# Attention-weight transposes moved from TensorE/PSUM to 32x32 VectorE transposes, with the split weights stored back in the adjacency ring and a fourth score bank

A Trainium2 kernel in raw Bass, reviewed for correctness before it was run.

## The reference

~~~python
import numpy as np
import jax
import jax.numpy as jnp
def _softmax(x, axis=-1):
    return jax.nn.softmax(x, axis=axis)
def _gelu(x):
    return jax.nn.gelu(x, approximate=True)
def _silu(x):
    return jax.nn.silu(x)
def _sigmoid(x):
    return jax.nn.sigmoid(x)
def _layernorm(x, axis=-1, eps=1e-5):
    m = jnp.mean(x, axis=axis, keepdims=True)
    v = jnp.var(x, axis=axis, keepdims=True)
    return (x - m) / jnp.sqrt(v + eps)
def _scatter_add(tgt, idx, src, axis=0):
    return tgt.at[idx].add(src)
def _segment_sum(src, seg, n):
    return jax.ops.segment_sum(src, seg, n)
kernel_name = 'mk_adj_resnorm_d2_adj_512_681569'
def setup_inputs(seed: int = 0):
    np.random.seed(seed)
    _w = jnp.asarray
    def _rec_inputs():
        import jax
        import jax.numpy as jnp
        _gk = jax.random.key(seed)
        x = -0.0002928 + 1 * jax.random.normal(jax.random.fold_in(_gk, 1), (4096, 512), jnp.float32)
        _a = jax.random.bernoulli(jax.random.fold_in(_gk, 2), 0.00195312, (4096, 4096))
        _a = jnp.logical_or(_a, jnp.swapaxes(_a, -1, -2))
        _a = jnp.logical_or(_a, jnp.eye(4096, dtype=bool))
        _af = _a.astype(jnp.float32)
        _af = _af * jax.random.uniform(jax.random.fold_in(_gk, 3), (4096, 4096), jnp.float32, 0.05, 5.41998)
        adj = _af
        return x, adj
    x, adj = _rec_inputs()
    def _L0_gnn_setup():
        import jax, jax.numpy as jnp
        import numpy as np
        N = 8192
        D = 512
        key = jax.random.key(seed)
        ks = jax.random.split(key, 6)
        s = 1.0 / np.sqrt(D)
        return {'x': jax.random.normal(ks[0], (N, D), jnp.float32), 'spatial_encoding': jax.random.normal(ks[1], (N, N), jnp.float32), 'edge_encoding': jax.random.normal(ks[2], (N, N), jnp.float32), 'Wq': jax.random.normal(ks[3], (D, D), jnp.float32) * s, 'bq': jnp.zeros((D,), jnp.float32), 'Wk': jax.random.normal(ks[4], (D, D), jnp.float32) * s, 'bk': jnp.zeros((D,), jnp.float32), 'Wv': jax.random.normal(ks[5], (D, D), jnp.float32) * s, 'bv': jnp.zeros((D,), jnp.float32)}
    _L0_gnn_all = _L0_gnn_setup()
    _L0_gnn_in = {k: v for k, v in _L0_gnn_all.items() if k in ('Wq', 'bq', 'Wk', 'bk', 'Wv', 'bv', )}
    del _L0_gnn_all
    def _L1_gnn_setup():
        import jax, jax.numpy as jnp
        import numpy as np
        NEG_INF = -10000000000.0
        LEAKY_ALPHA = 0.2
        key = jax.random.key(seed)
        k1, k2, k3, k4, k5 = jax.random.split(key, 5)
        N, F, H, D = (4096, 512, 8, 64)
        X = jax.random.normal(k1, (N, F), dtype=jnp.float32)
        A = jax.random.randint(k2, (N, N), 0, 2).astype(jnp.float32)
        W = jax.random.normal(k3, (H, F, D), dtype=jnp.float32) * (1.0 / np.sqrt(F))
        b = jnp.zeros((H, D), dtype=jnp.float32)
        a_self = jax.random.normal(k4, (H, D), dtype=jnp.float32) * (1.0 / np.sqrt(D))
        a_neigh = jax.random.normal(k5, (H, D), dtype=jnp.float32) * (1.0 / np.sqrt(D))
        return {'X': X, 'A': A, 'W': W, 'b': b, 'a_self': a_self, 'a_neigh': a_neigh}
    _L1_gnn_all = _L1_gnn_setup()
    _L1_gnn_in = {k: v for k, v in _L1_gnn_all.items() if k in ('W', 'b', 'a_self', 'a_neigh', )}
    del _L1_gnn_all
    return {
        "x": x,
        "adj": adj,
        "L0_gnn_Wq": _L0_gnn_in["Wq"],
        "L0_gnn_bq": _L0_gnn_in["bq"],
        "L0_gnn_Wk": _L0_gnn_in["Wk"],
        "L0_gnn_bk": _L0_gnn_in["bk"],
        "L0_gnn_Wv": _L0_gnn_in["Wv"],
        "L0_gnn_bv": _L0_gnn_in["bv"],
        "L1_gnn_W": _L1_gnn_in["W"],
        "L1_gnn_b": _L1_gnn_in["b"],
        "L1_gnn_a_self": _L1_gnn_in["a_self"],
        "L1_gnn_a_neigh": _L1_gnn_in["a_neigh"],
    }
def reference(x, adj, L0_gnn_Wq, L0_gnn_bq, L0_gnn_Wk, L0_gnn_bk, L0_gnn_Wv, L0_gnn_bv, L1_gnn_W, L1_gnn_b, L1_gnn_a_self, L1_gnn_a_neigh):
    import jax
    import jax.numpy as jnp
    def _L0_gnn_ref(x, spatial_encoding, edge_encoding, Wq, bq, Wk, bk, Wv, bv):
        import jax, jax.numpy as jnp
        import numpy as np
        N = 8192
        D = 512
        q = x @ Wq.T + bq
        k = x @ Wk.T + bk
        v = x @ Wv.T + bv
        scale = 1.0 / jnp.sqrt(jnp.asarray(q.shape[-1], q.dtype))
        a = q @ k.T * scale + spatial_encoding + edge_encoding
        attn = jax.nn.softmax(a, axis=-1)
        return attn @ v
    def _L1_gnn_ref(X, A, W, b, a_self, a_neigh):
        import jax, jax.numpy as jnp
        import numpy as np
        NEG_INF = -10000000000.0
        LEAKY_ALPHA = 0.2
        feats = jnp.einsum('nf,hfd->hnd', X, W)
        e_self = jnp.einsum('hnd,hd->hn', feats, a_self)
        e_neigh = jnp.einsum('hnd,hd->hn', feats, a_neigh)
        dense = e_self[:, :, None] + e_neigh[:, None, :]
        dense = jnp.where(dense >= 0, dense, LEAKY_ALPHA * dense)
        mask = NEG_INF * (1.0 - A)
        dense = dense + mask[None, :, :]
        attn = jax.nn.softmax(dense, axis=-1)
        out = jnp.einsum('hnm,hmd->hnd', attn, feats) + b[:, None, :]
        H, N, D = out.shape
        out = jnp.transpose(out, (1, 0, 2)).reshape(N, H * D)
        return jax.nn.relu(out)
    x = _layernorm(x + _L0_gnn_ref(x, adj, adj, L0_gnn_Wq, L0_gnn_bq, L0_gnn_Wk, L0_gnn_bk, L0_gnn_Wv, L0_gnn_bv), axis=-1)
    x = _layernorm(x + _L1_gnn_ref(x, adj, L1_gnn_W, L1_gnn_b, L1_gnn_a_self, L1_gnn_a_neigh), axis=-1)
    return x
_drawn_inputs = setup_inputs
def setup_inputs(seed=0):
    import zlib
    import numpy as np
    out = dict(_drawn_inputs(seed))
    spreads = {'L0_gnn_bq': (0.0, 0.1),
     'L0_gnn_bk': (0.0, 0.1),
     'L0_gnn_bv': (0.0, 0.1),
     'L1_gnn_b': (0.0, 0.1)}
    factors = {}
    for name, (base, spread) in spreads.items():
        noise = np.random.default_rng([zlib.crc32(name.encode()), seed]).standard_normal(out[name].shape)
        drawn = base * np.exp(spread * noise) if base else spread * noise
        out[name] = jnp.asarray(drawn.astype(out[name].dtype))
    for name, factor in factors.items():
        out[name] = (out[name] * factor).astype(out[name].dtype)
    return out
~~~

## The kernel before

This version passed the check below.

Parts that the change does not touch are left out, as marked.

~~~python
from contextlib import ExitStack
import concourse.bass as bass
from concourse import mybir
ALU = mybir.AluOpType
ACT = mybir.ActivationFunctionType
AX = mybir.AxisListType
F32 = mybir.dt.float32
F16 = mybir.dt.float16
U32 = mybir.dt.uint32
P = 128
LN2 = 0.6931471805599453
def adj_resnorm_kernel(nc, x, adj, wq, bq, wk, wv, bv, w1, b1, a_self, a_neigh, out):
    N, D = x.shape
    H, _, DH = w1.shape
    NT = N // P
    KC = D // P
    CH = 512
    NCH = N // CH
    JB = CH // P
    NG = NT // JB
    NQ = 4
    QW = N // NQ
    SLOTS = 3
    assert D == 512 and N % CH == 0 and H * DH == D and NT % 3 == 2 and NG % 2 == 0
    W_UP = 32.0
    XT_UP = 0.125
    Y_UP = 8.0
    XV_UP = 32.0
    X1_UP = 8.0
    B_UP = 16.0
    P_LOG2 = 14
    HALF_SCALE = 0.5 / float(D) ** 0.5
    NEG_INF = -1.0e10
    EPS = 1.0e-5
    ctx = ExitStack()
    with ctx:
        def sb(name, shape, dt):
            return ctx.enter_context(nc.sbuf_tensor(name, shape, dt))
        def sem(name):
            return ctx.enter_context(nc.semaphore(name))
        def dram(name, shape, dt):
            return nc.dram_tensor(name, shape, dt, kind="Internal").ap()
        xT = sb("xT", [P, 2, KC, N], F16)
        xv = sb("xv", [P, 2, NT, D], F16)
        ring = sb("ring", [P, SLOTS, N], F32)
        wvT = sb("wvT", [P, 2, KC, D], F16)
        w1s = sb("w1s", [P, 2, KC, D], F16)
        yq = sb("yq", [P, 2, KC, P], F16)
        pT = sb("pT", [P, 2, 2, CH], F16)
        post = sb("post", [P, D], F32)
        res = sb("res", [P, D], F32)
        postT = sb("postT", [P, 2, KC, P], F16)
        brow = sb("brow", [P, D], F16)
        sel_v = sb("sel_v", [P, P], F16)
        sel_b = sb("sel_b", [P, P], F16)
        ident = sb("ident", [P, P], F32)
        top2 = sb("top2", [P, NT, 2], F32)
        pick = sb("pick", [P, NT], U32)
        cand = sb("cand", [P, NQ, 8], F32)
        cidx = sb("cidx", [P, NQ, 8], U32)
        gidx = sb("gidx", [P, NQ, 8], F32)
        offs = sb("offs", [P, NQ, 8], F32)
        top8 = sb("top8", [P, 8], F32)
        pickf = sb("pickf", [P, 1], F32)
# ... lines 65 to 76 left out
        shift = sb("shift", [P, 1], F32)
        sums = sb("sums", [P, NQ], F32)
        rsum = sb("rsum", [P, 1], F32)
        rinv = sb("rinv", [P, 1], F32)
        stats = sb("stats", [P, 6], F32)
        mv = sb("mv", [P, 2], F32)
        ve = sb("ve", [P, 1], F32)
        rstd = sb("rstd", [P, 1], F32)
        flag = sb("flag", [1, 1], U32)
        wf = ring[:, 0, :].rearrange("p (a c n) -> p a c n", a=2, c=KC)
        m16 = ring[:, 1, 0:N // 2].bitcast(F16).rearrange("p (a c n) -> p a c n", a=2, c=KC)
        xs = [ring[:, 1, N // 2:N].rearrange("p (j n) -> p j n", j=JB),
              ring[:, 2, 0:N // 2].rearrange("p (j n) -> p j n", j=JB)]
        w16 = ring[:, 2, :].bitcast(F16).rearrange("p (w a c n) -> p w a c n", w=2, a=2, c=KC)
        ybuf = ring[:, 2, N // 2:N].bitcast(F16).rearrange("p (j a c n) -> p j a c n", j=JB, a=2, c=KC)
        wvf = xv[:, 0, 24:32, :].bitcast(F32).rearrange("p (c b) n -> p c (b n)", c=KC)
        w1f = xv[:, 1, 24:32, :].bitcast(F32).rearrange("p (c b) n -> p c (b n)", c=KC)
        prod = [xv[:, a, 16:24, :].bitcast(F32).rearrange("p (c b) n -> p c (b n)", c=KC) for a in range(2)]
        ab = [pT[:, s, :, :].bitcast(F32).rearrange("p a n -> p (a n)") for s in range(2)]
        yf = [res, post]
        usq = top2[:, :, :].rearrange("p t k -> p (t k)")[:, 0:KC * 2 * H]
        brf = yq[:, :, :, :].bitcast(F32).rearrange("p a c n -> p (a c n)")
        brh = postT[:, 0, :, :].rearrange("p c n -> p (c n)")
        brl = postT[:, 1, :, :].rearrange("p c n -> p (c n)")
        S = [ctx.enter_context(nc.psum_tensor(f"S{k}", [P, CH], F32)) for k in range(3)]
        PT = [ctx.enter_context(nc.psum_tensor(f"PT{k}", [P, CH], F32)) for k in range(2)]
        O = ctx.enter_context(nc.psum_tensor("O", [P, CH], F32))
        T = ctx.enter_context(nc.psum_tensor("T", [P, CH], F32))
        VF = ctx.enter_context(nc.psum_tensor("VF", [P, CH], F32))
        y_d = dram("y_scratch", [N, 2 * KC * P], F16)
        x1_d = dram("x1_scratch", [N, D], F32)
        f_d = dram("feats_scratch", [N, D], F32)
        wqk_in = [sem(f"wqk_in{o}") for o in range(KC)]
        bq_in, bq_hi, bq_lo, csum_set = map(sem, ("bq_in", "bq_hi", "bq_lo", "csum_set"))
        wv_in, w1_in, small_in, a_in = map(sem, ("wv_in", "w1_in", "small_in", "a_in"))
        xs_in = [sem("xs_in0"), sem("xs_in1")]
        const_set, brf_zero = sem("const_set"), sem("brf_zero")
        sel_set = sem("sel_set")
        ident_zero, ident_set = sem("ident_zero"), sem("ident_set")
# ... lines 116 to 141 left out
        NE = NT // JB
# ... lines 143 to 181 left out
        block = ctx.enter_context(nc.Block())
        def run_steps(eng, step, rounds, first=2):
            for s in range(first):
                step(s, s)
# ... lines 186 to 210 left out
        def _(sp):
# ... lines 212 to 229 left out
            for kc in range(KC):
                sp.dma_start(w1f[:, kc, :].rearrange("p (h d) -> p h d", h=H),
                             w1[:, kc * P:(kc + 1) * P, :].rearrange("h p d -> p h d")).then_inc(w1_in, 16)
            sp.wait_ge(m_ready, KC)
            load_x(1, 1)
# ... lines 235 to 246 left out
            sp.wait_ge(w_lo, KC)
            sp.dma_start(ring[:, 0, :], adj[0:P, :]).then_inc(adj_in, 16)
            with sp.Fori(1, NG // 2 - 1) as i:
                for k in range(2):
# ... lines 251 to 258 left out
            sp.wait_ge(y_out, 16 * NG)
            sp.wait_ge(yp_ready, KC * NG)
            sp.wait_ge(xv_hi, NG)
            sp.wait_ge(xv_lo, NG)
            sp.wait_ge(adj_in, 16)
            sp.dma_start(ring[:, 1, :], adj[P:2 * P, :]).then_inc(adj_in, 16)
            def step(s, c):
                if 1 <= c < NT - 1:
                    if c >= 2:
                        sp.wait_ge(pt_ready, (s - 1) * NCH)
                    sp.wait_ge(adj_in, s * 16 + 16)
                    sp.dma_start(ring[:, (c + 1) % SLOTS, :], adj[bass.ds((s + 1) * P, P), :]
                                 ).then_inc(adj_in, 16)
                if c >= 2:
                    sp.wait_ge(x1_set, s - 1)
                    sp.dma_start(x1_d[bass.ds((s - 2) * P, P), :], res[:, :]).then_inc(x1_out, 16)
                if c < NT - 1 and c != 1:
                    sp.wait_ge(s_ready, (s + 1) * NCH)
                    sp.dma_start(yq_flat, y_d[bass.ds((s + 1 + (c == 0)) * P, P), :]).then_inc(y_in, 16)
# ... lines 278 to 284 left out
                if c >= 2:
                    sp.wait_ge(f_set, s - 1)
                    sp.dma_start(f_d[bass.ds((s - 2) * P, P), :], post[:, :]).then_inc(f_out, 16)
                if c == NT:
                    sp.wait_ge(s_ready, NT * NCH)
# ... lines 290 to 329 left out
        def _(pool):
            pool.memset(brf[:, :], 0.0).then_inc(brf_zero, 1)
            pool.memset(ident[:, :], 0.0).then_inc(ident_zero, 1)
            pool.wait_ge(ident_zero, 1)
            pool.affine_select(out=ident[:, :], in_=ident[:, :], compare_op=ALU.not_equal, fill=1.0,
# ... lines 335 to 338 left out
            for q in range(NQ):
                last = pool.memset(offs[:, q, :], float(q * QW))
            last.then_inc(const_set, 1)
            pool.wait_ge(w1_in, 16 * KC)
            pool.wait_ge(a_in, 32)
            for k in range(2):
                for kc in range(KC):
                    pool.tensor_tensor(prod[k][:, kc, :], w1f[:, kc, :], ab[k], ALU.mult).then_inc(prod_set, 1)
            def step(s, c):
                if c >= 2:
# ... lines 349 to 371 left out
        def _(pe):
            Y = [S[0], S[1], S[2], VF]
            X = [PT[0], PT[1], O, T]
            def split_product(psum, sta, mov, n, first=True, last=True):
                for k in range(n):
                    for a, b in ((0, 0), (0, 1), (1, 0)):
# ... lines 378 to 380 left out
            for o in range(KC):
                pe.wait_ge(w_lo, o + 1)
                for ic in range(KC):
# ... lines 384 to 386 left out
                    if o == KC - 1:
                        mm.then_inc(m_ready, 1)
            pe.wait_ge(bq_lo, 1)
            for jc in range(KC):
                for o in range(KC):
                    for a in range(2):
                        mm = pe.matmul(T[:, 2 * jc:2 * jc + 2], w16[:, 1, a, o, jc * P:(jc + 1) * P], bq16[:, o, :],
                                       start=(o + a == 0), stop=(o == KC - 1 and a == 1))
            mm.then_inc(c_ready, 1)
            pe.wait_ge(ident_set, 1)
            def transposed(g, c):
                pe.wait_ge(xs_in[c % 2], (g - c % 2) * 8 + 16)
                for kc in range(KC):
                    if c >= 1:
                        pe.wait_ge(xt_lo, g * KC + (kc + 1 - KC))
                    if c == 1:
                        pe.wait_ge(wvT_lo, kc + 1)
                    if c == 0 and kc == KC - 1:
                        pe.wait_ge(csum_set, 1)
                    for j in range(JB):
                        mm = pe.transpose(X[kc][:, j * P:(j + 1) * P], xs[c % 2][:, j, kc * P:(kc + 1) * P],
                                          ident[:, :])
                    mm.then_inc(xt_ready, 1)
            def queries(g, c, jcs):
                pe.wait_ge(xt_lo, g * KC + KC)
                if c == 0:
                    pe.wait_ge(m_lo, KC)
                for jc in jcs:
                    if c >= 1:
                        pe.wait_ge(y_hi, g * KC + (jc + 1 - KC))
                    split_product(Y[jc][:, :], lambda a, k: m16[:, a, k, jc * P:(jc + 1) * P],
                                  lambda b, k: xT[:, b, k, bass.ds(g * CH, CH)], KC).then_inc(yp_ready, 1)
            def between(n):
                if n == 0:
                    pe.wait_ge(wv_in, 16)
                    for ic in range(KC):
                        for o in range(KC):
                            mm = pe.transpose(X[ic][:, o * P:(o + 1) * P], wvf[:, o, ic * P:(ic + 1) * P], ident[:, :])
                        mm.then_inc(wvT_ready, 1)
            run_groups(pe, transposed, queries, between)
            def scores(s, c, k):
                if k == 0:
                    pe.wait_ge(y_in, s * 16 + 16)
                    if c == 0:
                        pe.wait_ge(y_hi, KC * NG)
                n = c * NCH + k
                if n >= 3:
                    pe.wait_ge(s_used, s * NCH + (k - 2))
                tile_queries = postT if c == 1 else yq
                split_product(S[n % 3][:, :], lambda a, kc: tile_queries[:, a, kc, :],
                              lambda b, kc: xT[:, b, kc, k * CH:(k + 1) * CH], KC).then_inc(s_ready, 1)
            def transpose_exponentials(t, c, g):
                pe.wait_ge(p_ready, t * NQ + (g // 2 + 1))
                if c * NCH + g >= 2:
                    pe.wait_ge(pt_lo, t * NCH + (g - 1))
                for j in range(JB):
                    m = (g * JB + j) * P
                    mm = pe.transpose(PT[g % 2][:, j * P:(j + 1) * P], ring[:, c % SLOTS, m:m + P], ident[:, :])
                mm.then_inc(pt_ready, 1)
            def values(t, c, g):
                pe.wait_ge(pt_lo, t * NCH + (g + 1))
                if g == 0 and c >= 1:
                    pe.wait_ge(ctx_set, t)
                split_product(O[:, :], lambda a, j: pT[:, g % 2, a, j * P:(j + 1) * P],
                              lambda b, j: xv[:, b, g * JB + j, :], JB, g == 0, g == NCH - 1).then_inc(pv_done, 1)
            def transpose_ctx(t):
                pe.wait_ge(ctx_set, t + 1)
                for kc in range(KC):
                    mm = pe.transpose(T[:, kc * P:(kc + 1) * P], post[:, kc * P:(kc + 1) * P], ident[:, :])
                mm.then_inc(ctxT_ready, 1)
            def project_values(t, c):
                pe.wait_ge(ctxT_lo, t + 1)
                if c >= 1:
                    pe.wait_ge(f_set, t)
                pe.matmul(VF[:, :], sel_v[:, :], brow[:, :], start=True, stop=False)
                split_product(VF[:, :], lambda a, k: postT[:, a, k, :], lambda b, k: wvT[:, b, k, :], KC, False
                              ).then_inc(v_ready, 1)
            def transpose_x1(t):
                pe.wait_ge(x1_set, t + 1)
                for kc in range(KC):
                    mm = pe.transpose(T[:, kc * P:(kc + 1) * P], res[:, kc * P:(kc + 1) * P], ident[:, :])
                mm.then_inc(x1T_ready, 1)
            def feats(t):
                pe.wait_ge(x1T_lo, t + 1)
                pe.matmul(VF[:, :], sel_b[:, :], brow[:, :], start=True, stop=False)
                split_product(VF[:, :], lambda a, k: postT[:, a, k, :], lambda b, k: w1s[:, b, k, :], KC, False
                              ).then_inc(f_ready, 1)
            def step(s, c):
                score, value, follow = c < NT, 1 <= c <= NT, c >= 2
                for k in range(NCH):
                    if score:
                        scores(s, c, k)
                    if follow and k == 1:
                        transpose_ctx(s - 2)
                    if follow and k == 3:
                        project_values(s - 2, c - 2)
                    if follow and k == 6:
                        transpose_x1(s - 2)
                    if value and k in (4, 5):
                        transpose_exponentials(s - 1, c - 1, k - 4)
                for g in range(NCH):
                    if value and g + 2 < NCH:
                        transpose_exponentials(s - 1, c - 1, g + 2)
                    if value:
                        values(s - 1, c - 1, g)
                    if follow and g == 1:
                        feats(s - 2)
                if c == NT:
                    pe.wait_ge(s_used, NT * NCH)
                    pe.wait_ge(onesq_set, 1)
                    pe.matmul(S[1][:, 0:1], onesq, usum[:, :], start=True, stop=True).then_inc(usum_ready, 1)
            pe.wait_ge(br_set, 1)
# ... lines 499 to 503 left out
            def general():
                with pe.Fori(0, NT) as t:
                    pe.wait_ge(gx_in, t * 16 + 16)
                    pe.wait_ge(gT_copied, t + 1)
                    for kc in range(KC):
                        mm = pe.transpose(T[:, kc * P:(kc + 1) * P], res[:, kc * P:(kc + 1) * P], ident[:, :])
                    mm.then_inc(gT_ready, 1)
                    pe.wait_ge(gT_copied, t + 2)
                    pe.wait_ge(ge_copied, t * 2 + 1)
# ... lines 513 to 515 left out
                    for kc in range(KC):
                        mm = pe.matmul(S[1][:, 0:H], g_xT[:, kc * P:(kc + 1) * P], u[:, kc, 0:H],
                                       start=(kc == 0), stop=(kc == KC - 1))
                    mm.then_inc(ge_ready, 1)
                pe.wait_ge(gf_in, 16)
                with pe.Fori(0, H) as h:
                    with pe.Fori(0, NT) as t:
                        n = h * NT + t
                        pe.wait_ge(g_exp, n + 1)
                        for g in range(NCH):
                            pe.wait_ge(g_pc, n * NCH + max(g - 1, 0) + 1)
                            for j in range(JB):
                                m = (g * JB + j) * P
                                mm = pe.transpose(PT[g % 2][:, j * P:(j + 1) * P], g_z[:, m:m + P], ident[:, :])
                            mm.then_inc(g_tr, 1)
                            pe.wait_ge(g_pc, n * NCH + (g + 1) + 1)
                            if g == 0:
                                pe.wait_ge(g_o, n + 1)
                            for j in range(JB):
                                mm = pe.matmul(O[:, 0:DH], g_p[g % 2][:, j * P:(j + 1) * P],
                                               g_feats[:, g * JB + j, bass.ds(h * DH, DH)],
                                               start=(g == 0 and j == 0), stop=(g == NCH - 1 and j == JB - 1))
                            mm.then_inc(g_mm, 1)
            if_general(pe, general, (gT_ready, ge_ready, g_tr, g_mm))
        @block.scalar
        def _(act):
            Y = [S[0], S[1], S[2], VF]
            X = [PT[0], PT[1], O, T]
            def scaled(dst, src, scale):
                return nc.scalar.activation(dst, src, ACT.Copy, scale=scale)
            for o in range(KC):
                act.wait_ge(wqk_in[o], 32)
                scaled(w16[:, :, 0, o, :], wf[:, :, o, :], W_UP).then_inc(w_hi, 1)
            act.wait_ge(bq_in, 16)
            scaled(bq16[:, :, 0], bqc[:, :], B_UP).then_inc(bq_hi, 1)
            for ic in range(KC):
                act.wait_ge(m_ready, ic + 1)
                scaled(m16[:, 0, ic, :], Y[ic][:, :], 1.0 / W_UP).then_inc(m_hi, 1)
            def transposed(g, c):
                for kc in range(KC):
                    act.wait_ge(xt_ready, g * KC + (kc + 1))
                    scaled(xT[:, 0, kc, bass.ds(g * CH, CH)], X[kc][:, :], XT_UP).then_inc(xt_hi, 1)
                act.wait_ge(xs_in[c % 2], (g - c % 2) * 8 + 16)
                scaled(xv[:, 0, bass.ds(g * JB, JB), :], xs[c % 2], XV_UP).then_inc(xv_hi, 1)
            def queries(g, c, jcs):
                for jc in jcs:
# ... lines 562 to 566 left out
                    nc.scalar.activation(yf[jc % 2][:, :], Y[jc][:, :], ACT.Identity, bias=c8[:, jc:jc + 1],
                                         scale=HALF_SCALE * Y_UP / (W_UP * XT_UP)).then_inc(y_f, 1)
                    if jc == 0:
                        if c >= 1:
# ... lines 571 to 573 left out
                    nc.scalar.activation(ybuf[:, :, 0, jc, :], Y[jc][:, :].rearrange("p (j n) -> p j n", j=JB),
                                         ACT.Identity, bias=c8[:, jc:jc + 1],
                                         scale=HALF_SCALE * Y_UP / (W_UP * XT_UP)).then_inc(y_hi, 1)
            def between(n):
                if n == 0:
                    for ic in range(KC):
                        act.wait_ge(wvT_ready, ic + 1)
                        scaled(wvT[:, 0, ic, :], X[ic][:, :], W_UP).then_inc(wvT_hi, 1)
                if n == 1:
                    act.wait_ge(w1_in, 16 * KC)
                    scaled(w1s[:, 0], w1f, W_UP).then_inc(w1_hi, 1)
                if n == 3:
                    act.wait_ge(w1_lo, 1)
                    act.wait_ge(u_set, 2)
            run_groups(act, transposed, queries, between)
            def exponentials(s, c, q):
                if q == 0:
                    act.wait_ge(shift_set, s + 1)
                    if c >= 1:
                        act.wait_ge(rsum_set, s)
                row = ring[:, c % SLOTS, q * QW:(q + 1) * QW]
                nc.scalar.activation(row, row, ACT.Exp, bias=shift[:, :], scale=2.0,
                                     accum_out=sums[:, q:q + 1]).then_inc(p_ready, 1)
            def exponentials_hi(t, c, g):
                act.wait_ge(pt_ready, t * NCH + (g + 1))
                if c * NCH + g >= 2:
                    act.wait_ge(pv_done, t * NCH + (g - 1))
                scaled(pT[:, g % 2, 0, :], PT[g % 2][:, :], 1.0).then_inc(pt_hi, 1)
            def step(s, c):
                score, value, follow = c < NT, 1 <= c <= NT, c >= 2
                if follow:
                    act.wait_ge(ctxT_ready, s - 1)
                    if c >= 3:
                        act.wait_ge(f_ready, s - 2)
                    scaled(postT[:, 0].rearrange("p c n -> p (c n)"), T[:, :], 1.0).then_inc(ctxT_hi, 1)
                if value:
                    for g in range(2):
                        exponentials_hi(s - 1, c - 1, g)
                if follow:
                    act.wait_ge(x1T_ready, s - 1)
                    scaled(postT[:, 0].rearrange("p c n -> p (c n)"), T[:, :], X1_UP).then_inc(x1T_hi, 1)
                for g in range(2, NCH):
                    if score and g - 2 < NQ:
                        exponentials(s, c, g - 2)
                    if value:
                        exponentials_hi(s - 1, c - 1, g)
                    if follow and g == 4:
                        act.wait_ge(f_ready, s - 1)
                        scaled(post[:, :], VF[:, :], 1.0 / (W_UP * X1_UP)).then_inc(f_set, 1)
                if value:
                    act.wait_ge(pv_done, s * NCH)
                    act.wait_ge(rinv_set, s)
                    if c >= 2:
                        act.wait_ge(f_out, s * 16 - 16)
                    nc.scalar.activation(post[:, :], O[:, :], ACT.Identity, scale=rinv[:, :]).then_inc(ctx_set, 1)
            run_steps(act, step, NT // 3)
            def normalise(e):
                act.wait_ge(e_rstd, e + 1)
                for t in range(e * JB, (e + 1) * JB):
                    nc.scalar.activation(got[:, t, :], got[:, t, :], ACT.Identity, bias=e_nm[:, t:t + 1],
                                         scale=e_r[:, t:t + 1]).then_inc(e_out, 1)
            for e in range(NE):
                tiles = slice(e * JB, (e + 1) * JB)
# ... lines 637 to 641 left out
            def general():
                with act.Fori(0, NT) as t:
                    act.wait_ge(gT_ready, t + 2)
                    act.wait_ge(ge_ready, t + 1)
                    scaled(g_xT, T[:, :], 1.0).then_inc(gT_copied, 1)
                with act.Fori(0, H) as h:
                    with act.Fori(0, NT) as t:
# ... lines 649 to 652 left out
                        for g in range(NCH):
                            act.wait_ge(g_tr, n * NCH + (g + 1) + 1)
                            act.wait_ge(g_mm, n * NCH + max(g - 1, 0) + 1)
                            scaled(g_p[g % 2], PT[g % 2][:, :], 1.0).then_inc(g_pc, 1)
            if_general(act, general, (gT_copied, g_pc))
        @block.vector
        def _(dve):
            Y = [S[0], S[1], S[2], VF]
            X = [PT[0], PT[1], O, T]
            def lo_part(dst, src, scale, hi):
                return dve.scalar_tensor_tensor(out=dst, in0=src, scalar=scale, in1=hi, op0=ALU.mult,
                                                op1=ALU.subtract)
            dve.memset(sel_v[0:64, :], W_UP * XV_UP / B_UP)
            dve.memset(sel_v[64:P, :], 0.0)
            dve.memset(sel_b[0:64, :], 0.0)
            dve.memset(sel_b[64:P, :], W_UP * X1_UP / B_UP).then_inc(sel_set, 1)
            def wait_apart(semaphore, value):
                dve.wait_ge(semaphore, value)
                dve.nop(nofuse=True)
            for o in range(KC):
                dve.wait_ge(w_hi, o + 1)
                lo_part(w16[:, :, 1, o, :], wf[:, :, o, :], W_UP, w16[:, :, 0, o, :]).then_inc(w_lo, 1)
            dve.wait_ge(bq_hi, 1)
            lo_part(bq16[:, :, 1], bqc[:, :], B_UP, bq16[:, :, 0]).then_inc(bq_lo, 1)
            for ic in range(KC):
                dve.wait_ge(m_hi, ic + 1)
                lo_part(m16[:, 1, ic, :], Y[ic][:, :], 1.0 / W_UP, m16[:, 0, ic, :]).then_inc(m_lo, 1)
            dve.wait_ge(c_ready, 1)
            dve.tensor_reduce(csum[:, :], T[:, 0:2 * KC].rearrange("p (c b) -> p c b", b=2), AX.X, ALU.add
# ... lines 682 to 685 left out
            def between(n):
                if n == 0:
                    for ic in range(KC):
                        dve.wait_ge(wvT_hi, ic + 1)
                        lo_part(wvT[:, 1, ic, :], X[ic][:, :], W_UP, wvT[:, 0, ic, :]).then_inc(wvT_lo, 1)
                if n == 1:
                    dve.wait_ge(small_in, 16 * 4)
# ... lines 693 to 696 left out
                    for k in range(4):
                        last = dve.tensor_copy(brow[32 * k:32 * k + 32, :], (brl if k % 2 else brh)[32 * k:32 * k + 32, :])
                    last.then_inc(br_set, 1)
                if n == 2:
                    dve.wait_ge(w1_hi, 1)
                    lo_part(w1s[:, 1], w1f, W_UP, w1s[:, 0]).then_inc(w1_lo, 1)
                if n in (2, 3):
                    k = n - 2
# ... lines 705 to 721 left out
            def transposed(g, c):
                for kc in range(KC):
                    dve.wait_ge(xt_hi, g * KC + (kc + 1))
                    cols = bass.ds(g * CH, CH)
                    lo_part(xT[:, 1, kc, cols], X[kc][:, :], XT_UP, xT[:, 0, kc, cols]).then_inc(xt_lo, 1)
                dve.wait_ge(xv_hi, g + 1)
                tiles = bass.ds(g * JB, JB)
                lo_part(xv[:, 1, tiles, :].rearrange("p t n -> p (t n)"), xs[c % 2].rearrange("p t n -> p (t n)"),
                        XV_UP, xv[:, 0, tiles, :].rearrange("p t n -> p (t n)")).then_inc(xv_lo, 1)
            def queries(g, c, jcs):
                for jc in jcs:
                    dve.wait_ge(y_hi, g * KC + (jc + 1))
                    src = yf[jc % 2][:, :].rearrange("p (j n) -> p j n", j=JB)
                    dve.tensor_tensor(ybuf[:, :, 1, jc, :], src, ybuf[:, :, 0, jc, :], ALU.subtract).then_inc(y_lo, 1)
            def scan(t, c, q):
                if q == 0:
                    wait_apart(adj_in, t * 16 + 16)
                part = ring[:, c % SLOTS, q * QW:(q + 1) * QW]
                dve.max(cand[:, q, :], part).then_inc(cand_set, 1)
                wait_apart(cand_set, t * NQ + (q + 1))
                dve.max_index(cidx[:, q, :], cand[:, q, :], part).then_inc(cidx_set, 1)
            def scan_row(t):
                cf = cand[:, :, :].rearrange("p q k -> p (q k)")
                gf = gidx[:, :, :].rearrange("p q k -> p (q k)")
                wait_apart(cand_set, t * NQ + NQ)
                dve.max(top8[:, :], cf).then_inc(top_set, 1)
                dve.wait_ge(cidx_set, t * NQ + NQ)
                dve.tensor_tensor(gf, cidx[:, :, :].rearrange("p q k -> p (q k)"),
                                  offs[:, :, :].rearrange("p q k -> p (q k)"), ALU.add).then_inc(gidx_set, 1)
                dve.wait_ge(top_set, t + 1)
                dve.wait_ge(gidx_set, t + 1)
                dve.scalar_tensor_tensor(out=gf, in0=cf, scalar=top8[:, 0:1], in1=gf, op0=ALU.is_equal,
                                         op1=ALU.mult, accum_out=pickf[:, :]).then_inc(pickf_set, 1)
                dve.tensor_copy(top2[:, bass.ds(t, 1), :].rearrange("p t k -> p (t k)"), top8[:, 0:2]
                                ).then_inc(scan_set, 1)
                dve.wait_ge(pickf_set, t + 1)
                dve.tensor_scalar(pick[:, bass.ds(t, 1)], pickf[:, :], float(N - 1), None, ALU.min
                                  ).then_inc(scan_set, 1)
            def scan_beside(c, k):
                if c == 0 and 3 <= k < 3 + NQ:
                    scan(1, 1, k - 3)
                if c == 0 and k == 3 + NQ:
                    scan_row(1)
            def logits(s, c, k):
                if k == 0:
                    dve.wait_ge(cidx_set, s * NQ + NQ)
                wait_apart(s_ready, s * NCH + (k + 1))
                part = ring[:, c % SLOTS, k * CH:(k + 1) * CH]
                dve.tensor_tensor_reduce(out=part, in0=S[(c * NCH + k) % 3][:, :], in1=part, scale=1.0,
                                         scalar=-3.0e38, op0=ALU.add, op1=ALU.max,
                                         accum_out=cmax[:, k:k + 1]).then_inc(s_used, 1)
                scan_beside(c, k)
            def step(s, c):
                score, value, follow = c < NT, 1 <= c <= NT, c >= 2
                if score:
                    logits(s, c, 0)
                if value:
                    dve.wait_ge(p_ready, s * NQ)
                    dve.tensor_reduce(rsum[:, :], sums[:, :], AX.X, ALU.add).then_inc(rsum_set, 1)
                if score:
                    logits(s, c, 1)
                if value:
                    dve.wait_ge(rsum_set, s)
                    if c >= 2:
                        dve.wait_ge(ctx_set, s - 1)
                    dve.reciprocal(rinv[:, :], rsum[:, :]).then_inc(rinv_set, 1)
                if follow:
                    dve.wait_ge(ctxT_hi, s - 1)
                    lo_part(postT[:, 1].rearrange("p c n -> p (c n)"), T[:, :], 1.0,
                            postT[:, 0].rearrange("p c n -> p (c n)")).then_inc(ctxT_lo, 1)
                if score:
                    logits(s, c, 2)
                    logits(s, c, 3)
                if follow:
                    dve.wait_ge(v_ready, s - 1)
                    dve.wait_ge(res_in, s * 16 - 16)
                    dve.scalar_tensor_tensor(out=res[:, :], in0=VF[:, :], scalar=1.0 / (W_UP * XV_UP), in1=res[:, :],
                                             op0=ALU.mult, op1=ALU.add).then_inc(h_set, 1)
                    dve.wait_ge(h_set, s - 1)
                    dve.bn_stats(stats[:, :], res[:, :]).then_inc(stats_set, 1)
                    wait_apart(stats_set, s - 1)
                    dve.bn_aggr(mv[:, :], stats[:, :]).then_inc(mv_set, 1)
                if score:
                    logits(s, c, 4)
                if value:
                    exponentials_lo(s - 1, 0)
                if follow:
                    dve.wait_ge(rstd_set, s - 1)
                    dve.tensor_scalar(res[:, :], res[:, :], mv[:, 0:1], rstd[:, :], ALU.subtract, ALU.mult
                                      ).then_inc(x1_set, 1)
                if score:
                    logits(s, c, 5)
                if value:
                    exponentials_lo(s - 1, 1)
                if score:
                    logits(s, c, 6)
                if follow:
                    dve.wait_ge(x1T_hi, s - 1)
                    lo_part(postT[:, 1].rearrange("p c n -> p (c n)"), T[:, :], X1_UP,
                            postT[:, 0].rearrange("p c n -> p (c n)")).then_inc(x1T_lo, 1)
                if score:
                    logits(s, c, 7)
                    dve.wait_ge(s_used, (s + 1) * NCH)
                    dve.tensor_reduce(rmax[:, :], cmax[:, :], AX.X, ALU.max).then_inc(rmax_set, 1)
                    dve.wait_ge(rmax_set, s + 1)
                    if c >= 1:
                        dve.wait_ge(p_ready, s * NQ)
                    dve.tensor_scalar(shift[:, :], rmax[:, :], -2.0, P_LOG2 * LN2, ALU.mult, ALU.add
                                      ).then_inc(shift_set, 1)
                for g in range(2, NCH):
                    if value:
                        exponentials_lo(s - 1, g)
                    if 1 <= c < NT - 1 and g - 2 < NQ:
                        scan(s + 1, c + 1, g - 2)
                    if 1 <= c < NT - 1 and g - 2 == NQ:
                        scan_row(s + 1)
            def exponentials_lo(t, g):
                dve.wait_ge(pt_hi, t * NCH + (g + 1))
                dve.tensor_tensor(pT[:, g % 2, 1, :], PT[g % 2][:, :], pT[:, g % 2, 0, :], ALU.subtract
                                  ).then_inc(pt_lo, 1)
            def prove_single():
                t2 = top2[:, :, :].rearrange("p t k -> p (t k)")
                mask, mag = okw[:, 64:128], okw[:, 128:192]
                by_row = mask.rearrange("p (t k) -> p t k", k=2)
                need, gap = okw[:, 192:224], okw[:, 224:256]
                steps = [0]
                def then(ins):
                    steps[0] += 1
# ... lines 850 to 953 left out
_INS = ["x", "adj", "L0_gnn_Wq", "L0_gnn_bq", "L0_gnn_Wk", "L0_gnn_Wv", "L0_gnn_bv", "L1_gnn_W", "L1_gnn_b",
        "L1_gnn_a_self", "L1_gnn_a_neigh"]
def kernel(**inputs):
# ... lines 957 to 961 left out
    for name in _INS:
        a = np.ascontiguousarray(inputs[name])
        arrays[f"in_{name}"] = a
        args.append(nc.dram_tensor(f"in_{name}", a.shape, mybir.dt.from_np(a.dtype), kind="ExternalInput").ap())
    out = nc.dram_tensor("out", inputs["x"].shape, F32, kind="ExternalOutput").ap()
# ... lines 967 to 970 left out
~~~

## The change

The change takes the transposes of the exponentials off TensorE. VectorE transposes each quarter row in 32x32 blocks into an fp32 scratch `eT`. ScalarE then writes the fp16 high part and VectorE the low part over the quarter's own bytes in `ring`. The freed PSUM bank `PT[0]` becomes a fourth score bank, so scores can run further ahead of the logits. Semaphore counts drop from eight chunks per row to four quarters, and `pv_done` counts whole rows.

~~~diff
--- before.py
+++ after.py
@@ -45,9 +45,9 @@
         ring = sb("ring", [P, SLOTS, N], F32)
         wvT = sb("wvT", [P, 2, KC, D], F16)
         w1s = sb("w1s", [P, 2, KC, D], F16)
         yq = sb("yq", [P, 2, KC, P], F16)
-        pT = sb("pT", [P, 2, 2, CH], F16)
+        eT = sb("eT", [P, QW], F32)
         post = sb("post", [P, D], F32)
         res = sb("res", [P, D], F32)
         postT = sb("postT", [P, 2, KC, P], F16)
         brow = sb("brow", [P, D], F16)
@@ -82,8 +82,9 @@
         mv = sb("mv", [P, 2], F32)
         ve = sb("ve", [P, 1], F32)
         rstd = sb("rstd", [P, 1], F32)
         flag = sb("flag", [1, 1], U32)
+        pT = ring[:, :, :].bitcast(F16).rearrange("p s (q a n) -> p s q a n", q=NQ, a=2)
         wf = ring[:, 0, :].rearrange("p (a c n) -> p a c n", a=2, c=KC)
         m16 = ring[:, 1, 0:N // 2].bitcast(F16).rearrange("p (a c n) -> p a c n", a=2, c=KC)
         xs = [ring[:, 1, N // 2:N].rearrange("p (j n) -> p j n", j=JB),
               ring[:, 2, 0:N // 2].rearrange("p (j n) -> p j n", j=JB)]
@@ -91,9 +92,9 @@
         ybuf = ring[:, 2, N // 2:N].bitcast(F16).rearrange("p (j a c n) -> p j a c n", j=JB, a=2, c=KC)
         wvf = xv[:, 0, 24:32, :].bitcast(F32).rearrange("p (c b) n -> p c (b n)", c=KC)
         w1f = xv[:, 1, 24:32, :].bitcast(F32).rearrange("p (c b) n -> p c (b n)", c=KC)
         prod = [xv[:, a, 16:24, :].bitcast(F32).rearrange("p (c b) n -> p c (b n)", c=KC) for a in range(2)]
-        ab = [pT[:, s, :, :].bitcast(F32).rearrange("p a n -> p (a n)") for s in range(2)]
+        ab = [eT[:, s * D:(s + 1) * D] for s in range(2)]
         yf = [res, post]
         usq = top2[:, :, :].rearrange("p t k -> p (t k)")[:, 0:KC * 2 * H]
         brf = yq[:, :, :, :].bitcast(F32).rearrange("p a c n -> p (a c n)")
         brh = postT[:, 0, :, :].rearrange("p c n -> p (c n)")
@@ -102,8 +103,9 @@
         PT = [ctx.enter_context(nc.psum_tensor(f"PT{k}", [P, CH], F32)) for k in range(2)]
         O = ctx.enter_context(nc.psum_tensor("O", [P, CH], F32))
         T = ctx.enter_context(nc.psum_tensor("T", [P, CH], F32))
         VF = ctx.enter_context(nc.psum_tensor("VF", [P, CH], F32))
+        SC = [S[0], S[1], S[2], PT[0]]
         y_d = dram("y_scratch", [N, 2 * KC * P], F16)
         x1_d = dram("x1_scratch", [N, D], F32)
         f_d = dram("feats_scratch", [N, D], F32)
         wqk_in = [sem(f"wqk_in{o}") for o in range(KC)]
@@ -264,9 +266,9 @@
             sp.dma_start(ring[:, 1, :], adj[P:2 * P, :]).then_inc(adj_in, 16)
             def step(s, c):
                 if 1 <= c < NT - 1:
                     if c >= 2:
-                        sp.wait_ge(pt_ready, (s - 1) * NCH)
+                        sp.wait_ge(pv_done, s - 1)
                     sp.wait_ge(adj_in, s * 16 + 16)
                     sp.dma_start(ring[:, (c + 1) % SLOTS, :], adj[bass.ds((s + 1) * P, P), :]
                                  ).then_inc(adj_in, 16)
                 if c >= 2:
@@ -429,27 +431,22 @@
                     pe.wait_ge(y_in, s * 16 + 16)
                     if c == 0:
                         pe.wait_ge(y_hi, KC * NG)
                 n = c * NCH + k
-                if n >= 3:
-                    pe.wait_ge(s_used, s * NCH + (k - 2))
+                if n >= len(SC):
+                    pe.wait_ge(s_used, s * NCH + (k + 1 - len(SC)))
                 tile_queries = postT if c == 1 else yq
-                split_product(S[n % 3][:, :], lambda a, kc: tile_queries[:, a, kc, :],
+                split_product(SC[n % len(SC)][:, :], lambda a, kc: tile_queries[:, a, kc, :],
                               lambda b, kc: xT[:, b, kc, k * CH:(k + 1) * CH], KC).then_inc(s_ready, 1)
-            def transpose_exponentials(t, c, g):
-                pe.wait_ge(p_ready, t * NQ + (g // 2 + 1))
-                if c * NCH + g >= 2:
-                    pe.wait_ge(pt_lo, t * NCH + (g - 1))
-                for j in range(JB):
-                    m = (g * JB + j) * P
-                    mm = pe.transpose(PT[g % 2][:, j * P:(j + 1) * P], ring[:, c % SLOTS, m:m + P], ident[:, :])
-                mm.then_inc(pt_ready, 1)
             def values(t, c, g):
-                pe.wait_ge(pt_lo, t * NCH + (g + 1))
+                pe.wait_ge(pt_lo, t * NQ + (g // 2 + 1))
                 if g == 0 and c >= 1:
                     pe.wait_ge(ctx_set, t)
-                split_product(O[:, :], lambda a, j: pT[:, g % 2, a, j * P:(j + 1) * P],
-                              lambda b, j: xv[:, b, g * JB + j, :], JB, g == 0, g == NCH - 1).then_inc(pv_done, 1)
+                first = (g % 2) * CH
+                mm = split_product(O[:, :], lambda a, j: pT[:, c % SLOTS, g // 2, a, first + j * P:first + (j + 1) * P],
+                                   lambda b, j: xv[:, b, g * JB + j, :], JB, g == 0, g == NCH - 1)
+                if g == NCH - 1:
+                    mm.then_inc(pv_done, 1)
             def transpose_ctx(t):
                 pe.wait_ge(ctx_set, t + 1)
                 for kc in range(KC):
                     mm = pe.transpose(T[:, kc * P:(kc + 1) * P], post[:, kc * P:(kc + 1) * P], ident[:, :])
@@ -481,13 +478,9 @@
                     if follow and k == 3:
                         project_values(s - 2, c - 2)
                     if follow and k == 6:
                         transpose_x1(s - 2)
-                    if value and k in (4, 5):
-                        transpose_exponentials(s - 1, c - 1, k - 4)
                 for g in range(NCH):
-                    if value and g + 2 < NCH:
-                        transpose_exponentials(s - 1, c - 1, g + 2)
                     if value:
                         values(s - 1, c - 1, g)
                     if follow and g == 1:
                         feats(s - 2)
@@ -593,36 +586,32 @@
                         act.wait_ge(rsum_set, s)
                 row = ring[:, c % SLOTS, q * QW:(q + 1) * QW]
                 nc.scalar.activation(row, row, ACT.Exp, bias=shift[:, :], scale=2.0,
                                      accum_out=sums[:, q:q + 1]).then_inc(p_ready, 1)
-            def exponentials_hi(t, c, g):
-                act.wait_ge(pt_ready, t * NCH + (g + 1))
-                if c * NCH + g >= 2:
-                    act.wait_ge(pv_done, t * NCH + (g - 1))
-                scaled(pT[:, g % 2, 0, :], PT[g % 2][:, :], 1.0).then_inc(pt_hi, 1)
+            def exponentials_hi(t, c, q):
+                act.wait_ge(pt_ready, t * NQ + (q + 1))
+                scaled(pT[:, c % SLOTS, q, 0, :], eT[:, :], 1.0).then_inc(pt_hi, 1)
             def step(s, c):
                 score, value, follow = c < NT, 1 <= c <= NT, c >= 2
                 if follow:
                     act.wait_ge(ctxT_ready, s - 1)
                     if c >= 3:
                         act.wait_ge(f_ready, s - 2)
                     scaled(postT[:, 0].rearrange("p c n -> p (c n)"), T[:, :], 1.0).then_inc(ctxT_hi, 1)
-                if value:
-                    for g in range(2):
-                        exponentials_hi(s - 1, c - 1, g)
-                if follow:
                     act.wait_ge(x1T_ready, s - 1)
                     scaled(postT[:, 0].rearrange("p c n -> p (c n)"), T[:, :], X1_UP).then_inc(x1T_hi, 1)
-                for g in range(2, NCH):
-                    if score and g - 2 < NQ:
-                        exponentials(s, c, g - 2)
-                    if value:
-                        exponentials_hi(s - 1, c - 1, g)
-                    if follow and g == 4:
-                        act.wait_ge(f_ready, s - 1)
-                        scaled(post[:, :], VF[:, :], 1.0 / (W_UP * X1_UP)).then_inc(f_set, 1)
+                if score:
+                    for q in range(NQ):
+                        exponentials(s, c, q)
+                    exponentials_hi(s, c, 0)
+                if follow:
+                    act.wait_ge(f_ready, s - 1)
+                    scaled(post[:, :], VF[:, :], 1.0 / (W_UP * X1_UP)).then_inc(f_set, 1)
+                if score:
+                    for q in range(1, NQ):
+                        exponentials_hi(s, c, q)
                 if value:
-                    act.wait_ge(pv_done, s * NCH)
+                    act.wait_ge(pv_done, s)
                     act.wait_ge(rinv_set, s)
                     if c >= 2:
                         act.wait_ge(f_out, s * 16 - 16)
                     nc.scalar.activation(post[:, :], O[:, :], ACT.Identity, scale=rinv[:, :]).then_inc(ctx_set, 1)
@@ -756,22 +745,27 @@
                                 ).then_inc(scan_set, 1)
                 dve.wait_ge(pickf_set, t + 1)
                 dve.tensor_scalar(pick[:, bass.ds(t, 1)], pickf[:, :], float(N - 1), None, ALU.min
                                   ).then_inc(scan_set, 1)
-            def scan_beside(c, k):
+            def beside(s, c, k):
                 if c == 0 and 3 <= k < 3 + NQ:
                     scan(1, 1, k - 3)
                 if c == 0 and k == 3 + NQ:
                     scan_row(1)
+                if c == 1 and k % 2 == 0:
+                    transpose_quarter(0, 0, k // 2)
+                    exponentials_lo(0, 0, k // 2)
+                if 1 <= c < NT - 1 and k in (5, 6):
+                    scan(s + 1, c + 1, k - 5)
             def logits(s, c, k):
                 if k == 0:
                     dve.wait_ge(cidx_set, s * NQ + NQ)
                 wait_apart(s_ready, s * NCH + (k + 1))
                 part = ring[:, c % SLOTS, k * CH:(k + 1) * CH]
-                dve.tensor_tensor_reduce(out=part, in0=S[(c * NCH + k) % 3][:, :], in1=part, scale=1.0,
+                dve.tensor_tensor_reduce(out=part, in0=SC[(c * NCH + k) % len(SC)][:, :], in1=part, scale=1.0,
                                          scalar=-3.0e38, op0=ALU.add, op1=ALU.max,
                                          accum_out=cmax[:, k:k + 1]).then_inc(s_used, 1)
-                scan_beside(c, k)
+                beside(s, c, k)
             def step(s, c):
                 score, value, follow = c < NT, 1 <= c <= NT, c >= 2
                 if score:
                     logits(s, c, 0)
@@ -802,18 +796,14 @@
                     wait_apart(stats_set, s - 1)
                     dve.bn_aggr(mv[:, :], stats[:, :]).then_inc(mv_set, 1)
                 if score:
                     logits(s, c, 4)
-                if value:
-                    exponentials_lo(s - 1, 0)
                 if follow:
                     dve.wait_ge(rstd_set, s - 1)
                     dve.tensor_scalar(res[:, :], res[:, :], mv[:, 0:1], rstd[:, :], ALU.subtract, ALU.mult
                                       ).then_inc(x1_set, 1)
                 if score:
                     logits(s, c, 5)
-                if value:
-                    exponentials_lo(s - 1, 1)
                 if score:
                     logits(s, c, 6)
                 if follow:
                     dve.wait_ge(x1T_hi, s - 1)
@@ -827,18 +817,28 @@
                     if c >= 1:
                         dve.wait_ge(p_ready, s * NQ)
                     dve.tensor_scalar(shift[:, :], rmax[:, :], -2.0, P_LOG2 * LN2, ALU.mult, ALU.add
                                       ).then_inc(shift_set, 1)
-                for g in range(2, NCH):
-                    if value:
-                        exponentials_lo(s - 1, g)
-                    if 1 <= c < NT - 1 and g - 2 < NQ:
-                        scan(s + 1, c + 1, g - 2)
-                    if 1 <= c < NT - 1 and g - 2 == NQ:
+                for q in range(NQ):
+                    if score and c >= 1:
+                        transpose_quarter(s, c, q)
+                    if 1 <= c < NT - 1 and q < 2:
+                        scan(s + 1, c + 1, q + 2)
+                    if 1 <= c < NT - 1 and q == 2:
                         scan_row(s + 1)
-            def exponentials_lo(t, g):
-                dve.wait_ge(pt_hi, t * NCH + (g + 1))
-                dve.tensor_tensor(pT[:, g % 2, 1, :], PT[g % 2][:, :], pT[:, g % 2, 0, :], ALU.subtract
+                    if score and c >= 1:
+                        exponentials_lo(s, c, q)
+            def transpose_quarter(t, c, q):
+                wait_apart(p_ready, t * NQ + (q + 1))
+                src = ring[:, c % SLOTS, q * QW:(q + 1) * QW].rearrange("p (m b i) -> p m b i", b=4, i=32)
+                dst = eT[:, :].rearrange("p (m b i) -> p m b i", b=4, i=32)
+                for a in range(4):
+                    for b in range(4):
+                        last = dve.transpose(dst[32 * b:32 * b + 32, :, a, :], src[32 * a:32 * a + 32, :, b, :])
+                last.then_inc(pt_ready, 1)
+            def exponentials_lo(t, c, q):
+                dve.wait_ge(pt_hi, t * NQ + (q + 1))
+                dve.tensor_tensor(pT[:, c % SLOTS, q, 1, :], eT[:, :], pT[:, c % SLOTS, q, 0, :], ALU.subtract
                                   ).then_inc(pt_lo, 1)
             def prove_single():
                 t2 = top2[:, :, :].rearrange("p t k -> p (t k)")
                 mask, mag = okw[:, 64:128], okw[:, 128:192]
~~~

## The check

The check is the build for the chip, then a run in the instruction-level simulator with its race detector on. The run must end, and the outputs must be finite and agree with the reference within bounds. The ways it can end:

A. it passes
B. a data race: two accesses to the same memory (SBUF, PSUM or DRAM) that nothing orders, a PSUM bank conflict among them
C. a semaphore race: a wait that different increments can meet, or an increment or clear that is not ordered with a wait and can change what the wait sees
D. deadlock or hang: instructions wait on each other for ever, whether the build finds the cycle, the simulator stops, or the run times out
E. NaN or inf turns up in an output or on the way
F. wrong values: finite, but they differ from the reference by more than the check allows
G. a read of memory that was never written or still holds another tile's data, or an access out of bounds
H. the build refuses the kernel: no space, an operand or instruction that the hardware rules do not allow, or a check of the builder such as low-precision accumulation
I. the chip stops the program with an error

## The review, before the run

**Layout.** `pT` views a slot as 4 × 2 × 1024 fp16. Quarter q therefore covers exactly the 4096 bytes of `ring[:, c % SLOTS, q * QW:(q + 1) * QW]`. The transposes give `dst[32b+k, m, a, i] = src[32a+i, m, b, k]`, which is key `m*128 + 32b + k` on partitions and query `32a + i` on columns. `values` reads column `(g % 2)*512 + j*128` of quarter `g // 2`, which is key block `g*4 + j` and matches `xv[:, b, g * JB + j, :]`. The sixteen calls cover all of `eT`, so nothing unwritten is read. SBUF use is unchanged: 4 KiB out, 4 KiB in.

**Ring slot within a row.**
- Exp to transpose is ordered by `wait_apart(p_ready, t * NQ + (q + 1))`.
- Transpose read to high-part write is ordered by `pt_ready`, and high to low by `pt_hi`.
- Low to matmul is ordered by `pe.wait_ge(pt_lo, t * NQ + (g // 2 + 1))`. It also covers the high part, because VectorE waited on `pt_hi`.

**Ring slot across rows.** The load of row s+1 overwrites row s-2. `sp.wait_ge(pv_done, s - 1)` is met exactly when rows 0..s-2 have been multiplied. ScalarE's `pv_done, s` before reading `O` for row s-1 is also right.

**Score banks.** n % 4 equals k % 4 in every trip. Reusing a bank needs n-3 increments of `s_used`, and the code waits for `s*8 + k - 3`. The first use of `PT[0]` (n = 3) has no `s_used` wait. Its last prologue reader is VectorE's `xt_lo`, and `queries` on PE already waited for `g * KC + KC` in the last group. At the end PE waits for `s_used, NT * NCH` before the general path can reuse the bank. ScalarE no longer reads it in the main loop.

**Deadlock.**
- Row 0: ScalarE step 0 blocks in `exponentials_hi(0,0,q)` until VectorE runs `beside` at c = 1, k = 0, 2, 4, 6. Their transposes need only `p_ready` 1..4, already in flight.
- Steady state: ScalarE takes ctxT, then x1T, then the exps. x1T needs PE's k = 6 slot, which needs `x1_set`. VectorE sets that before `logits(5)`, with no end-of-step work required.
- `exponentials_hi(s, c, 1)` sits behind `f_ready, s - 1`. `feats(s-2)` and the `values` ahead of it need row s-1's `pt_lo`, finished in VectorE's previous step, and `x1T_lo`, which VectorE raises before `logits(7)`.
- The scan of row s+1 at k = 5 needs a load gated by `pv_done` s-1, which PE reached before `scores(s, 0)`.
- The last row's quarters are made at c = NT-1 and used at c = NT. Totals are 128 for `pt_*` and 32 for `pv_done`.

**`ab` in `eT`.** The pool reads it and raises `prod_set`. VectorE presumably waits for that while forming `u` in hidden lines, long before its first transpose.

**Scan.** Quarters still run 0, 1, 2, 3, then `scan_row`, so the `cand_set` and `cidx_set` counts hold.

**Operands.** Each transpose has one SBUF input, so the two-input quadrant hang in the Trainium skill's VectorE page does not apply. Start partitions are multiples of 32 and both free dimensions are block multiples. A plain fp32 transpose moves values unchanged, so numerics match the earlier version.

**Least trusted place.** `eT` is a single buffer. `exponentials_lo(q)` reads it, and `transpose_quarter(q + 1)` overwrites it behind only a `p_ready` wait that says nothing about that read. ScalarE's read is covered, because VectorE waited on `pt_hi`. VectorE's own read is covered only by its in-order queue. This is a write after a read on one engine. The same skill page says the next operation does not start until the pipe empties, and its measured same-engine hazard is read-after-write. It should hold unless the detector demands a semaphore here. A lesser doubt is a hidden wait still using the old `pv_done` or `pt_*` counts, though every visible one was converted.

Chances: A 65, B 15, C 2, D 6, E 1, F 4, G 1, H 5, I 1.

Forecast: A

## The result

The version failed with a data race.

~~~text
RaceCondition: Single-core race (core 0)
WRITE(eT) without proper synchronization with prior op READ(eT) which is DVE instruction #188, but this WRITE is only synchronized with DVE instructions through #187.
Prior Instruction I-4136 : DVE TensorTensor wait:S[pt_hi]>=2 out=[dt.float16@ring_set+3072:[[24576, 128], [1, 1024]]] in=[dt.float32@eT_set:[[1024, 128], [1, 1024]], dt.float16@ring_set+2048:[[24576, 128], [1, 1024]]] op=AluOpType.subtract  update:S[pt_lo]++1
Current Instruction I-4145 : DVE StreamTranspose out=[dt.float32@eT_set:[[1024, 32], [128, 8], [1, 32]]] in=[dt.float32@ring_set+2048:[[12288, 32], [128, 8], [1, 32]]] 
~~~

## The repair

A later version passed the same check. Against the failing version:

~~~diff
--- before.py
+++ after.py
@@ -822,18 +822,20 @@
                     if score and c >= 1:
                         transpose_quarter(s, c, q)
                     if 1 <= c < NT - 1 and q < 2:
                         scan(s + 1, c + 1, q + 2)
                     if 1 <= c < NT - 1 and q == 2:
                         scan_row(s + 1)
                     if score and c >= 1:
                         exponentials_lo(s, c, q)
             def transpose_quarter(t, c, q):
+                if c + q > 0:
+                    dve.wait_ge(pt_lo, t * NQ + q)
                 wait_apart(p_ready, t * NQ + (q + 1))
                 src = ring[:, c % SLOTS, q * QW:(q + 1) * QW].rearrange("p (m b i) -> p m b i", b=4, i=32)
                 dst = eT[:, :].rearrange("p (m b i) -> p m b i", b=4, i=32)
                 for a in range(4):
                     for b in range(4):
                         last = dve.transpose(dst[32 * b:32 * b + 32, :, a, :], src[32 * a:32 * a + 32, :, b, :])
                 last.then_inc(pt_ready, 1)
             def exponentials_lo(t, c, q):
                 dve.wait_ge(pt_hi, t * NQ + (q + 1))
~~~

## Why

**The fault.** `eT` is a single fp32 scratch shared by all quarters. In `exponentials_lo`, VectorE reads it:

`dve.tensor_tensor(pT[:, c % SLOTS, q, 1, :], eT[:, :], pT[:, c % SLOTS, q, 0, :], ALU.subtract`

The next `transpose_quarter` overwrites it, also on VectorE, behind only `wait_apart(p_ready, t * NQ + (q + 1))`. `p_ready` is raised by ScalarE's exponentials and says nothing about the subtraction. The detector does not accept VectorE's program order as an ordering between the two.

**Which trip the message names.** The prior instruction waits for `S[pt_hi]>=2` and writes fp16 offset 3072, which is slot 0, quarter 1, part 1 (2048 + 1024). That is `exponentials_lo(0, 0, 1)`, issued by `beside` at c = 1, k = 2. The current instruction reads fp32 offset 2048, which is quarter 2 of slot 0. That is the first transpose (a = 0, b = 0) of `transpose_quarter(0, 0, 2)`, issued at k = 4.

**Why "through #187".** The subtraction is #188. Just before it in VectorE's code stands the last of quarter 1's sixteen transposes, which raises `pt_ready`. ScalarE waits for that and raises `pt_hi`, and the subtraction waits for `pt_hi`. So VectorE knows of its own work up to that transpose. By code order that transpose is #187.

Nothing later raises this knowledge before k = 4. `logits(s, c, 3)` and `logits(s, c, 4)` wait on `s_ready`. PE's scores for k = 4 needed `s_used` of only 8 + 4 + 1 - 4 = 9, which is the k = 0 logits, ahead of the subtraction.

**Why not an earlier or later pair of row 0.**
- Quarter 0 to quarter 1 is covered by accident. `dve.wait_ge(rsum_set, s)` stands between them, and VectorE raises `rsum_set` after quarter 0's subtraction.
- Quarter 2 to quarter 3 is covered by the scan at k = 5, which waits on VectorE's own `cand_set`.
- Only quarter 1 to quarter 2 has no such wait.

In later rows the end-of-step loop has the same gap at every q to q + 1. The scan there precedes the subtraction, and the next transposes follow it directly. The run stopped before reaching those trips, so this is read from the code (not run).

**The repair.** It adds only two lines:

`if c + q > 0:`
`dve.wait_ge(pt_lo, t * NQ + q)`

`pt_lo` is raised by the subtraction itself. The value `t * NQ + q` is the number of subtractions that precede this quarter, so the wait is met only when the last one has finished reading `eT`. It cannot deadlock, because every increment it needs stands earlier in VectorE's own order. The condition skips the first quarter of all, where the value would be 0.

This is a real ordering, not a silenced check. For q = 0 of later rows the wait looks redundant, since an `s_used` wait on VectorE's own work already intervenes.

The old code had the matching guard on the other engine. PE, which then refilled the old scratch, the PSUM bank `PT[g % 2]`, waited with `pe.wait_ge(pt_lo, t * NCH + (g - 1))`. The change deleted `transpose_exponentials` with that line and did not carry it over to VectorE.

**Not settled.** The failing run ends at the first race, so its output values are unknown.

## On a chip

Not settled by anything shown. The Trainium skill's VectorE page measures stale data for read-after-write on one engine without a semaphore, not for this write-after-read. It does say that a following instruction that is not held starts before the earlier one has finished, and by the page's model the first transpose after a subtraction in the end-of-step loop is not held, since both start in quadrant 0, so the overlap at least is possible.

## The review in hindsight

The review found the exact place and chose another letter. It wrote that VectorE's own read "is covered only by its in-order queue" and then that "It should hold unless the detector demands a semaphore here", giving A 65 and B 15.

What was assumed is that program order on VectorE is enough for a write after a read. Two things in the code spoke against that. `logits` holds `dve.wait_ge(cidx_set, s * NQ + NQ)` before it overwrites `part`, which VectorE's own `max_index` had read: the same hazard, on the same engine, guarded by a semaphore. And the diff removes the wait on `pt_lo` that stood before PE refilled the old scratch, the PSUM bank `PT[g % 2]`, and puts none before VectorE refills the new one.

The appeal to the VectorE page also stopped short. The same page says that an instruction that is not held starts earlier than the flush suggests.

The remaining step was to look, quarter by quarter, for a wait on a semaphore that VectorE raises with or after the subtraction. The k = 2 to k = 4 stretch has none.

## What to carry to other kernels

When a buffer's writer moves onto the engine that also reads it, the old cross-engine "buffer is free" wait still needs a successor. The detector here did not take same-engine program order as an ordering, and it flagged a write after a read just as it would across engines. For each reuse of a single scratch, look for a wait on a semaphore raised by the last reader on each engine that reads it. In the covered trips here, one raised by a later VectorE compute instruction served; an increment on a trailing nop does not by itself show that a compute reader has finished. Check every trip, because unrelated waits can cover some trips by accident and leave others open.
